# A change to a kernel

A Trainium2 kernel in raw Bass. Each change is traced through the code before it is run; then its result is given, and at the end why.

## The inputs

The reference program's inputs, by name, type and shape:

~~~text
L0_attn_hidden_states: float32 [2, 512, 512]
L0_attn_in_proj_w: float32 [18560, 512]
L0_attn_conv_w: float32 [10240, 1, 4]
L0_attn_conv_b: float32 [10240]
L0_attn_dt_bias: float32 [128]
L0_attn_D: float32 [128]
L0_attn_norm_w: float32 [8192]
L0_attn_out_proj_w: float32 [512, 8192]
L0_ffn_W_q: int32 [512, 512]
L0_ffn_scales: float32 [512, 8]
L0_ffn_zeros: float32 [512, 8]
L0_ffn_mask: int32 [512, 512]
L0_ffn_scale2: float32 [512, 1]
L0_ffn_bias: float32 [512]
L1_attn_Wq: float32 [4096, 512]
L1_attn_Wk: float32 [1024, 512]
L1_attn_Wv: float32 [1024, 512]
L1_attn_Wo: float32 [512, 4096]
L1_ffn_gate_wq: int32 [1376, 512]
L1_ffn_up_wq: int32 [1376, 512]
L1_ffn_down_wq: int32 [512, 1376]
L1_ffn_gate_scale: float32 [1376]
L1_ffn_up_scale: float32 [1376]
L1_ffn_down_scale: float32 [512]
~~~

## The kernel

This version passes the check below. Parts that the changes do not touch are left out, as marked.

~~~python
from collections import namedtuple
from contextlib import ExitStack
import concourse.bass as bass
from concourse import mybir
F32 = mybir.dt.float32
F16 = mybir.dt.float16
BF16 = mybir.dt.bfloat16
I32 = mybir.dt.int32
ALU = mybir.AluOpType
ACT = mybir.ActivationFunctionType
AX = mybir.AxisListType
P = 128
HS = 512
KT = HS // P
NB = 2
T = 512
TOK = NB * T
TT = TOK // P
CH = T // P
NG = 8
# ... lines 21 to 28 left out
def lead(words):
    return words.bitcast(BF16)[..., 1::2]
def rest(words):
    return words.bitcast(F16)[..., 0::2]
class Core:
    def __init__(self, nc, ctx):
        self.nc, self.ctx = nc, ctx
    def sb(self, name, shape, dt=F32, ctx=None):
        return (ctx or self.ctx).enter_context(self.nc.sbuf_tensor(name, shape, dt))
    def sem(self, name):
        return self.ctx.enter_context(self.nc.semaphore(name))
def product(nc, out, lhs, rhs, first, last, skip=False):
    nc.tensor.matmul(out, lhs[0], rhs[0], start=first, stop=False, skip_group_check=skip)
    nc.tensor.matmul(out, lhs[0], rhs[1], start=False, stop=False, skip_group_check=skip)
    return nc.tensor.matmul(out, lhs[1], rhs[0], start=False, stop=last, skip_group_check=skip)
# ... lines 44 to 48 left out
    gg, mm = g + m // 16, m % 16
# ... lines 50 to 71 left out
def wait(eng, sem, value):
    if not (isinstance(value, int) and value <= 0):
        eng.wait_ge(sem, value)
class Scan:
    def __init__(self, k, io, aw, ctx):
        self.k, self.nc, self.io = k, k.nc, io
        def sb(name, shape, dt=F32):
            return k.sb(name, shape, dt, ctx)
# ... lines 80 to 95 left out
        S = k.sem
# ... lines 97 to 102 left out
        self.step = S("step")
# ... lines 104 to 117 left out
    def load_wo(self, sp, g, i):
        if not (isinstance(g, int) and g * XT + i < 2):
            self.hold(sp, self.wo_ok, g * XT + (i - 1))
            self.hold(sp, self.wo_lead, g * XT + (i - 1))
        self.hold(sp, self.w_in[i], g * 48 + 32)
        sp.dma_start(self.wo[i % 2][:], self.io["w_o"][bass.ds(g, 1), i].squeeze(0)).then_inc(self.w_in[i], 16)
# ... lines 124 to 151 left out
    def project(self, w, b, bank, sem):
        k, x = self.k, slice(b * T, (b + 1) * T)
        for kt in range(KT):
            mm = product(self.nc, k.bank[bank][:, :], (lead(w[:, kt]), rest(w[:, kt])), (k.xhi[:, kt, x], k.xlo[:, kt, x]),
                         kt == 0, kt == KT - 1)
        mm.then_inc(sem, 1)
# ... lines 158 to 172 left out
def setup(k, io, sc):
    nc = k.nc
    with ExitStack() as tmp:
# ... lines 176 to 200 left out
        with nc.Block() as block:
# ... lines 202 to 242 left out
            def _(pe):
# ... lines 244 to 252 left out
                def project(q):
                    tile, bank, _ = first[q]
                    pe.wait_ge(sc.wx_ok, tile + 1)
                    sc.project(sc.wx[tile], 0, bank, sc.xp_ready)
# ... lines 257 to 288 left out
            def _(act):
# ... lines 290 to 315 left out
                def tap(q):
                    tile, bank, dst = first[q]
# ... lines 318 to 342 left out
            def _(dve):
# ... lines 344 to 371 left out
                def conv(q):
                    tile, bank, dst = first[q]
# ... lines 374 to 408 left out
class Linear:
    def __init__(self, k, io, sc, free, ctx):
        self.k, self.nc, self.io = k, k.nc, io
# ... lines 412 to 421 left out
        S = k.sem
        self.w_in, self.s2_in, self.b_in = [S(f"lin_in{i}") for i in range(KT)], S("lin_s2_in"), S("lin_b_in")
        self.made, self.split, self.b_ok, self.ones_ok = S("lin_made"), S("lin_split"), S("lin_b_ok"), S("lin_ones")
        self.ready, self.added = ([S(f"lin_{n}{b}") for b in range(NB)] for n in ("ready", "added"))
# ... lines 426 to 473 left out
        for kt in range(KT):
# ... lines 475 to 479 left out
    def add(self, dve, t, bank):
# ... lines 481 to 484 left out
def mixer(k, io, sc, aw):
    nc = k.nc
    with ExitStack() as tmp:
        def sb(name, shape, dt=F32):
            return k.sb(name, shape, dt, tmp)
        E = [sb(f"E{i}", [P, 2, CH, P]) for i in range(4)]
# ... lines 491 to 504 left out
        S = k.sem
        y_ready, st_ready, xt_ready, z_ready = S("y_ready"), S("st_ready"), S("xt_ready"), S("z_ready")
        out_half, cb_ready, bt_ready, ss_ready = S("out_half"), S("cb_ready"), S("bt_ready"), S("ss_ready")
        clip_done, exp_done, sq_done, hi_done, gz_done, bt_done = S("clip_done"), S("exp_done"), S("sq_done"), S("hi_done"), S("gz_done"), S("bt_done")
# ... lines 509 to 534 left out
        with nc.Block() as block:
# ... lines 536 to 777 left out
            def _(act):
                def decays(t):
                    act.wait_ge(sc.csr_in[t.i % 2], (t.g * 8 + (t.b * 4 + t.i // 2 + 1)) * 16)
                    for h in range(2):
                        for c in range(CH):
                            ins = nc.scalar.activation(E[t.i % 4][:, h, c], sc.csr[t.i % 2][:, h, c * P:(c + 1) * P], ACT.Relu,
                                                       scale=-1.0, bias=head(sc.cst, t, c, h))
# ... lines 785 to 879 left out
            def _(dve):
# ... lines 881 to 914 left out
                def add_output(units, b, half):
                    if half == 0:
                        dve.wait_ge(rstd_done, units)
                        dve.wait_ge(sc.resid_in, 16)
                    dve.wait_ge(out_half, units * 16 - (1 - half))
                    for c in (2 * half, 2 * half + 1):
                        add_chunk(b, c)
# ... lines 922 to 1106 left out
class LayerNorm:
    def __init__(self, k, name):
# ... lines 1109 to 1113 left out
        S = k.sem
# ... lines 1115 to 1125 left out
    def remainder(self, dve, t, bank, e):
# ... lines 1127 to 1129 left out
        self.nc.vector.tensor_tensor(self.k.xlo[:, :, s], bank[:, :].rearrange("p (i t) -> p i t", t=P),
                                     self.k.xhi[:, :, s], ALU.subtract).then_inc(self.lo, 1)
    def scale_and_shift(self, pool, t, e):
# ... lines 1133 to 1135 left out
        self.nc.gpsimd.tensor_scalar(rstd, self.mv[:, e % TT, 1:2], EPS, None, ALU.add).then_inc(self.var_eps, 1)
# ... lines 1137 to 1139 left out
        self.nc.gpsimd.tensor_scalar(self.shift[:, one], self.mv[:, e % TT, 0:1], rstd, -1.0,
                                     ALU.mult, ALU.mult).then_inc(self.shift_done, 1)
    def normalise(self, act, t, e):
        act.wait_ge(self.shift_done, e + 1)
        self.nc.scalar.activation(self.k.resid[:, t], self.k.resid[:, t], ACT.Identity, scale=self.rstd[:, e % TT:e % TT + 1],
                                  bias=self.shift[:, e % TT:e % TT + 1]).then_inc(self.normed, 1)
# ... lines 1146 to 1149 left out
    def turn(self, pe, t, bank, e):
        pe.wait_ge(self.normed, e + 1)
        for i in range(KT):
            mm = self.nc.tensor.transpose(bank[:, i * P:(i + 1) * P], self.k.resid[:, t, i * P:(i + 1) * P], self.k.ident[:])
        mm.then_inc(self.turned, 1)
THIRD_NORM, LAST_NORM = TT, 2 * TT
QH = 4
# ... lines 1157 to 1164 stand in the diff
    def __init__(self, k, io, ctx):
        self.k, self.nc, self.io = k, k.nc, io
        def sb(name, shape, dt=F32):
            return k.sb(name, shape, dt, ctx)
        self.wq, self.wkv = [sb("wq0", [P, KT, HS])], [sb("wkv0", [P, KT, 2 * P])]
        self.cos, self.sin, self.mask = sb("cos", [P, T]), sb("sin", [P, T]), sb("causal", [P, P])
        S = k.sem
# ... lines 1172 to 1174 left out
        def sb(name, shape):
            return self.k.sb(name, shape, F32, ctx)
# ... lines 1177 to 1183 left out
    def load(self, sp, g, s):
        for dst, name in ((self.wkv, "wkv"), (self.wq, "wq")):
            sp.dma_start(dst[s][:], self.io[name][bass.ds(g, 1)].squeeze(0)).then_inc(self.w_in[s], 16)
    def load_wo(self, sp, g, s):
        sp.dma_start(self.wo[s][:], self.io["wo"][bass.ds(g, 1)].squeeze(0)).then_inc(self.wo_in[s], 16)
    def load_tables(self, sp):
        for dst, name in ((self.cos, "cos"), (self.sin, "sin"), (self.mask, "causal")):
            sp.dma_start(dst[:], self.io[name]).then_inc(self.tabs_in, 16)
    def split(self, s, i):
        w = self.wkv[s][:] if i == 0 else (self.wq if i < 3 else self.wo)[s][:, 0:2] if i % 2 else (self.wq if i < 3 else self.wo)[s][:, 2:4]
        self.nc.gpsimd.tensor_tensor(rest(w), w, lead(w), ALU.subtract).then_inc(self.w_ok, 1)
# ... lines 1195 to 1205 left out
def attention(k, io, aw):
    nc = k.nc
    with ExitStack() as tmp:
        def sb(name, shape, dt=F32):
            return k.sb(name, shape, dt, tmp)
        wq, wkv, wo = aw.wq, aw.wkv, aw.wo
# ... lines 1212 to 1239 stand in the diff
            return (g * NB + b) * QH + h
        def is_last(g, b):
            return isinstance(g, int) and g == NG - 1 and b == NB - 1
        def unit_after(g, b):
            return (g, 1) if b == 0 else (g + 1, 0)
        def later(g, b, h, d):
            if h + d < QH:
                return g, b, h + d
            return None if is_last(g, b) else (*unit_after(g, b), h + d - QH)
        def ring_uses(g, b, h):
            uses = [("q", later(g, b, h, 3))] if later(g, b, h, 3) else []
            if h == 1 and not is_last(g, b):
                uses += [("k", unit_after(g, b)), ("v", unit_after(g, b))]
# ... lines 1253 to 1265 stand in the diff
                body(s, s, 0)
            with eng.Fori(1, NG // 2 - 1) as p:
                for s in range(2):
                    body(p * 2 + s, s, p)
            for s in range(2):
                body(NG - 2 + s, s, NG // 2 - 1)
# ... lines 1272 to 1288 stand in the diff
                def project(kind, bank, s, b, h):
                    x = slice(b * T, (b + 1) * T)
# ... lines 1291 to 1309 stand in the diff
                        bank, at = S_AT[i]
                        out = k.bank[bank][:, at:at + (i + 1) * P]
# ... lines 1312 to 1368 stand in the diff
                            attend(n, g, b)
# ... lines 1370 to 1376 stand in the diff
                            if is_last(g, b) and h >= 2:
                                pe.wait_ge(exp_done, NG * NB * QH)
                                ln.turn(pe, h - 2, k.bank[h], N + h - 2)
# ... lines 1380 to 1387 stand in the diff
                    if t == 1:
                        pe.wait_ge(ln.lo, N + 1)
                        ln.turn(pe, 3, k.bank[2], N + 3)
                    if t == 3:
                        pe.wait_ge(ln.lo, N + 2)
                        ln.turn(pe, 4, k.bank[3], N + 4)
                pe.wait_ge(ln.lo, N + 3)
                ln.turn(pe, 5, k.bank[4], N + 5)
            @block.scalar
# ... lines 1397 to 1446 stand in the diff
                            if later(g, b, h, 2):
                                exps(n + 2, h + 2)
                            if is_last(g, b) and h >= 1:
                                ln.normalise(act, h - 1, N + h - 1)
# ... lines 1451 to 1453 left out
                for t, bank in ((2, 4), (3, 2), (4, 3), (5, 4)):
                    if t < 5:
                        ln.normalise(act, t + 1, N + t + 1)
                    ln.leading(act, t, k.bank[bank], N + t)
# ... lines 1458 to 1480 stand in the diff
                    for i, (bank, at, blocks) in enumerate(((2, 3 * P, 1), (3, 2 * P, 2), (4, P, 1))):
                        x = k.bank[bank][:, at:at + blocks * P].rearrange("p (b t) -> p b t", t=P)
                        nc.vector.tensor_tensor(x, x, aw.mask[:].unsqueeze(1).to_broadcast([P, blocks, P]), ALU.add).then_inc(masked, 1)
                    for i in (3, 2, 0, 1):
                        bank, at = S_AT[i]
                        dve.wait_ge(masked, 3 * n + (1, 3, 2, 2)[(3, 1, 2, 0).index(i)])
                        nc.vector.tensor_reduce(mx[h % 2][:, i:i + 1], k.bank[bank][:, at:at + (i + 1) * P], AX.X,
                                                ALU.max).then_inc(max_done, 1)
                    dve.wait_ge(max_done, 4 * n + 4)
                    nc.vector.tensor_scalar(nmx[h % 2][:], mx[h % 2][:], -SCALE, None, ALU.mult).then_inc(nmax_done, 1)
                def scales(n, h):
                    dve.wait_ge(exp_done, n + 1)
# ... lines 1493 to 1519 stand in the diff
                        for h in range(QH):
                            n = item(g, b, h)
# ... lines 1522 to 1537 stand in the diff
                            nc.vector.scalar_tensor_tensor(out=olo[b][:, h], in0=k.bank[7][:, :], scalar=1.0 / P_SCALE,
                                                           in1=ohi[b][:, h], op0=ALU.mult,
                                                           op1=ALU.subtract).then_inc(pv_free, 1)
                            for i, (kind, what) in enumerate(uses):
                                if kind == "o":
                                    ahead, bank = ring(g, b, h, i)
                                    add_output(1 - b, ahead, bank, what, g * NB + b - 1)
                            if is_last(g, b):
                                ln.moments(dve, h, N + h)
                                if h >= 2:
# ... lines 1548 to 1554 stand in the diff
            @block.gpsimd
            def _(pool):
                def add_k(u, b):
                    pool.wait_ge(k_mul, 3 * u + 3)
                    nc.gpsimd.tensor_tensor(kT[:], kT[:], krot[:], ALU.add).then_inc(k_ok, 1)
                def add_q(n, h):
                    pool.wait_ge(q_mul, 3 * n + 3)
                    nc.gpsimd.tensor_tensor(qT[h % 2][:], qT[h % 2][:], qrot[h % 2][:], ALU.add).then_inc(q_ok, 1)
                def rest_of_q(n, h):
                    pool.wait_ge(q_hi, n + 1)
# ... lines 1565 to 1580 stand in the diff
                def body(g, s, p):
                    for b in range(NB):
                        for h in range(QH):
                            n = item(g, b, h)
                            if is_last(g, b) and h >= 1:
                                ln.scale_and_shift(pool, h - 1, N + h - 1)
                            if later(g, b, h, 2):
# ... lines 1588 to 1594 stand in the diff
                                add_k(g * NB + b + 1, 1 - b)
                            i = (None, None, 0, 1, 2, None, 3, 4)[QH * b + h]
                            if i is not None and not is_last(g, 1):
# ... lines 1598 to 1606 left out
                    ln.scale_and_shift(pool, t, N + t)
INTER = 1376
# ... lines 1609 to 1626 stand in the diff
        pool.wait_ge(k.ffn_in, 16 * FFN_LOADS)
    j = step // 2
    if step % 2 == 0:
        w, kt = (k.gi, j) if j < KT else (k.ui, j - KT)
        k.nc.gpsimd.tensor_copy(lead(w[:, kt]), w[:, kt]).then_inc(k.gu_ok, 1)
    else:
# ... lines 1633 to 1644 stand in the diff
        hlo = [sb(f"hlo{i}", [P, T], F16) for i in range(2)]
# ... lines 1646 to 1652 stand in the diff
        scaled, added = S("fscaled"), S("fadded")
        def tiles(eng, body):
            for b in range(NB):
# ... lines 1656 to 1660 left out
                body(b * IT + IT - 1, b, IT - 1, (IT - 1) % 2, LAST, False, True)
        def par(b, parity):
            return (b * IT + parity) % 2
# ... lines 1664 to 1669 stand in the diff
                sp.wait_ge(stored, 16 * TT)
            @block.tensor
            def _(pe):
                def gate_up(n, b, i, parity, rows):
                    x = slice(b * T, (b + 1) * T)
                    q = par(b, parity)
                    if isinstance(n, int) and n == 0:
                        pe.wait_ge(gu_ok, KT)
# ... lines 1678 to 1684 left out
                    if isinstance(n, int) and n == 0:
                        pe.wait_ge(gu_ok, 2 * KT)
# ... lines 1687 to 1693 left out
                def down(n, b, i, parity, rows, first, last):
                    q = par(b, parity)
                    if b == 0 and first:
                        pe.wait_ge(d_ok, IT)
# ... lines 1698 to 1726 left out
            def _(act):
                act.wait_ge(k.ffn_in, 16 * FFN_LOADS)
                def body(n, b, i, parity, rows, first, last):
# ... lines 1730 to 1736 left out
                    nc.scalar.activation(th[q][0:rows], k.bank[q][0:rows, :], ACT.Silu,
                                         scale=k.gs[0:rows, bass.ds(i, 1)]).then_inc(silu_done, 1)
                    act.wait_ge(h_done, n + 1)
                    nc.scalar.copy(hhi[q][0:rows], h[q][0:rows]).then_inc(hi_done, 1)
# ... lines 1741 to 1750 left out
            def _(dve):
                for t in (6, 7):
                    ln.moments(dve, t, THIRD_NORM + t)
# ... lines 1754 to 1761 stand in the diff
                    dve.wait_ge(u_ready, n + 1)
                    nc.vector.scalar_tensor_tensor(out=h[q][0:rows], in0=k.bank[2 + q][0:rows, :], scalar=sc[0:rows, bass.ds(i, 1)],
                                                   in1=th[q][0:rows], op0=ALU.mult, op1=ALU.mult).then_inc(h_done, 1)
# ... lines 1765 to 1776 stand in the diff
                        nc.vector.tensor_tensor(k.resid[:, m], k.resid[:, m], add[t][:], ALU.add).then_inc(added, 1)
                    if last and b == 0:
                        for t in range(CH):
                            scale(t)
                    if last and b:
                        for t in range(CH):
                            scale(t)
                            add_down(t)
                            dve.wait_ge(added, b * CH + t + 1)
# ... lines 1786 to 1789 left out
                    if b and isinstance(i, int) and i == 1:
                        dve.wait_ge(added, CH)
# ... lines 1792 to 1795 left out
            def _(pool):
                for t in (6, 7):
                    ln.scale_and_shift(pool, t, THIRD_NORM + t)
                def body(n, b, i, parity, rows, first, last):
                    q = par(b, parity)
                    pool.wait_ge(hi_done, n + 1)
                    nc.gpsimd.tensor_tensor(hlo[q][0:rows], h[q][0:rows], hhi[q][0:rows], ALU.subtract).then_inc(lo_done, 1)
# ... lines 1803 to 1808 left out
def program(nc, io, out):
    with ExitStack() as ctx:
        k = Core(nc, ctx)
        k.bank = [ctx.enter_context(nc.psum_tensor(f"bank{i}", [P, 512], F32)) for i in range(8)]
        k.resid = k.sb("resid", [P, TT, HS])
        k.xhi = k.sb("xhi", [P, KT, TOK], F16)
        k.xlo = k.sb("xlo", [P, KT, TOK], F16)
        k.ident = k.sb("identity", [P, P])
        k.mhalf = k.sb("mhalf", [P, 1])
        k.norms = [LayerNorm(k, f"n{b}_") for b in range(NB)]
        with ExitStack() as early:
            aw = AttentionWeights(k, io, early)
            with ExitStack() as mix:
                sc = Scan(k, io, aw, mix)
                setup(k, io, sc)
# ... lines 1824 to 1836 stand in the diff
        return np.ascontiguousarray(w.reshape(-1, n, w.shape[1]).transpose(1, 0, 2))
    inter = NG * GC
# ... lines 1839 to 1853 left out
    scaled = np.where(wavelen > low_wl, inv / 8.0, inv)
# ... lines 1855 to 1858 left out
    cos, sin = np.cos(ang).astype(np.float32), np.sin(ang).astype(np.float32)
# ... lines 1860 to 1894 left out
def kernel(**inputs):
# ... lines 1896 to 1899 left out
    arrays, io = {}, {}
    for name, a in layouts({n: np.asarray(a) for n, a in inputs.items()}).items():
        a = np.ascontiguousarray(a)
        arrays["in_" + name] = a
        io[name] = nc.dram_tensor("in_" + name, a.shape, mybir.dt.from_np(a.dtype), kind="ExternalInput").ap()
    for name in ("cs_rows", "ecs_rows"):
        io[name] = nc.dram_tensor(name, (NG, HPG, TOK), F32, kind="Internal").ap()
# ... lines 1907 to 1909 left out
~~~

## The check

Each version is built for the chip and then run in the instruction-level simulator with its race detector on. The run must end, and the outputs must be finite and agree with the reference within bounds. A version can fail by a data race, a semaphore race, a deadlock, NaN or inf, wrong values, a read of memory that it has not written, or a refusal by the build. The simulator fills memory that was never written with NaN and refuses most reads of bytes that still belong to an earlier tile. The race detector takes semaphore waits and drains, with what follows from them, as order. Queue order serves between TensorE's matmuls and transposes, except in the row-tile case below; on another engine it does not order a compute instruction's write after an earlier compute instruction's read, whatever the distance. It also counts as data races, when nothing orders them, two engines on one PSUM bank and 32-partition quadrant, reads included; two matmuls from different row tiles of one tiling mode into one bank and quadrant; and two Pool instructions in which different Q7 cores both read or both write the same 16 partitions, the cores being counted from each operand's start partition. A wait on an engine's compute instruction covers its earlier compute instructions. Most reads of SBUF or PSUM bytes last written under another tensor's name are refused, padding included.

## Change 1, to the kernel above

~~~diff
--- before.py
+++ after.py
@@ -1157,8 +1157,8 @@
 SCALE = float(P) ** -0.5
 P_OFF = [896, 1024, 512, 0]
 S_AT = [(3, 384), (4, 0), (3, 0), (2, 0)]
-T_OFF = [0, 512, 896, 1152]
-T_AT = [(5, 0), (6, 0), (5, 0), (5, 256)]
+P_BLOCKS = 20
+RING = (0, 1, 5, 6)
 W_PIECES = 5
 P_SCALE = 1024.0
 class AttentionWeights:
@@ -1212,28 +1212,28 @@
         cos, sin = aw.cos, aw.sin
         tabs_in, w_in, wo_in, w_ok = aw.tabs_in, aw.w_in, aw.wo_in, aw.w_ok
         kT = sb("kT", [P, T])
-        v = sb("v", [P, CH, P])
         qT = [sb(f"qT{i}", [P, T]) for i in range(2)]
         qrot = [sb(f"qrot{i}", [P, T]) for i in range(2)]
         krot = sb("krot", [P, T])
-        pr = [sb(f"probs{i}", [P, 1280]) for i in range(2)]
+        pr = sb("probs", [P, 1280])
         qhi, qlo = ([sb(f"q{n}{i}", [P, T], F16) for i in range(4)] for n in ("hi", "lo"))
         khi, klo = ([sb(f"k{n}{i}", [P, T], F16) for i in range(NB)] for n in ("hi", "lo"))
         vhi, vlo = ([sb(f"v{n}{i}", [P, CH, P], F16) for i in range(NB)] for n in ("hi", "lo"))
-        pthi, ptlo = sb("pthi", [P, 1280], F16), sb("ptlo", [P, 1280], F16)
+        ph = [sb(f"phalves{i}", [P, P_BLOCKS * P], F16) for i in range(2)]
+        pt = sb("pturned", [P, P_BLOCKS, P], F16)
         ohi, olo = ([sb(f"o{n}{i}", [P, QH, T], F16) for i in range(NB)] for n in ("hi", "lo"))
         mx = [sb(f"mx{i}", [P, CH]) for i in range(2)]
         nmx = [sb(f"nmx{i}", [P, CH]) for i in range(2)]
         sums = [sb(f"sums{i}", [P, CH]) for i in range(2)]
         rsum = [sb(f"rsum{i}", [P, CH]) for i in range(2)]
         S = k.sem
-        proj_ready, sc_ready, pt_ready, pv_ready = S("aproj_ready"), S("sc_ready"), S("pt_ready"), S("pv_ready")
+        proj_ready, sc_ready, pt_in, pv_ready = S("aproj_ready"), S("sc_ready"), S("pt_in"), S("pv_ready")
         proj_free, q_mul, k_mul = S("aproj_free"), S("q_mul"), S("k_mul")
-        q_ok, k_ok, v_ok = S("q_ok"), S("k_ok"), S("v_ok")
-        max_done, nmax_done, exp_done, scaled, rsum_done, norm_done = S("max_done"), S("nmax_done"), S("aexp_done"), S("sums_scaled"), S("rsum_done"), S("norm_done")
+        q_ok, k_ok = S("q_ok"), S("k_ok")
+        max_done, nmax_done, exp_done, scaled, rsum_done = S("max_done"), S("nmax_done"), S("aexp_done"), S("sums_scaled"), S("rsum_done")
         masked = S("amasked")
-        q_hi, q_lo, kv_hi, kv_lo = S("q_hi"), S("q_lo"), S("kv_hi"), S("kv_lo")
-        pt_hi, pt_lo = S("pt_hi"), S("pt_lo")
+        q_hi, q_lo, kv_hi, k_lo, v_lo = S("q_hi"), S("q_lo"), S("kv_hi"), S("k_lo"), S("v_lo")
+        p_hi, p_lo, step = S("p_hi"), S("p_lo"), S("att_step")
         ohi_done, pv_free, added = S("ohi_done"), S("pv_free"), S("att_added")
         ln, N = k.norms[0], THIRD_NORM
         def item(g, b, h):
@@ -1253,13 +1253,18 @@
             if not (isinstance(g, int) and g == 0 and b == 0):
                 uses += [("o", h)]
             return uses
-        EVAC = ((5, 0, 512), (6, 512, 384), (5, 896, 384))
+        def leading_blocks(h, i):
+            return ph[h % 2][:].rearrange("p (b t) -> p b t", t=P)[:, i + 1:6 * i + 2:5, :]
+        def probs(i):
+            return pr[:, P_OFF[i]:P_OFF[i] + (i + 1) * P].rearrange("p (b t) -> p b t", t=P)
         PRO = 5
         def ring(g, b, h, i):
             ahead = sum(len(ring_uses(g, b, x)) for x in range(h)) + i
             if not (isinstance(g, int) and g == 0 and b == 0):
                 ahead -= QH
-            return (g * NB + b) * 10 + (PRO + ahead), (PRO + ahead) % 2
+            return (g * NB + b) * 10 + (PRO + ahead), k.bank[RING[(b * 10 + PRO + ahead) % 4]]
+        def ring_free(pe, ahead):
+            wait(pe, proj_free, ahead - 3)
         LAST_OUT = (NG * NB - 1) * 10 + (PRO - QH) + 5
         def pairs(eng, body):
             for s in range(2):
@@ -1272,17 +1277,31 @@
         with nc.Block() as block:
             @block.sync
             def _(sp):
+                def turn(n, h):
+                    sp.wait_ge(p_lo, n + 1)
+                    sp.sem_inc(step, 1)
+                    if not (isinstance(n, int) and n == 0):
+                        sp.wait_ge(pv_ready, n)
+                        sp.sem_inc(step, 1)
+                    sp.dma_start_transpose(out=pt[:], in_=ph[h % 2][:]).then_inc(pt_in, 16)
                 aw.load_wo(sp, 0, 0)
                 aw.load(sp, 1, 1)
                 aw.load_wo(sp, 1, 1)
-                load_swiglu(k, io, sp)
+                turn(0, 0)
                 def body(g, s, p):
-                    if not (isinstance(g, int) and g in (0, NG - 1)):
-                        sp.wait_ge(proj_ready, ring(g, 0, QH - 1, 1)[0] + 1)
-                        aw.load_wo(sp, g + 1, 1 - s)
-                    if not (isinstance(g, int) and g >= NG - 2):
-                        sp.wait_ge(proj_ready, ring(g, 1, 0, 0)[0] + 1)
-                        aw.load(sp, g + 2, s)
+                    for b in range(NB):
+                        for h in range(QH):
+                            n = item(g, b, h)
+                            if later(g, b, h, 1):
+                                turn(n + 1, h + 1)
+                            if isinstance(g, int) and g < 2:
+                                load_swiglu(k, io, sp, n)
+                            if b == 0 and h == QH - 1 and not (isinstance(g, int) and g in (0, NG - 1)):
+                                sp.wait_ge(proj_ready, ring(g, 0, QH - 1, 1)[0] + 1)
+                                aw.load_wo(sp, g + 1, 1 - s)
+                            if b == 1 and h == 0 and not (isinstance(g, int) and g >= NG - 2):
+                                sp.wait_ge(proj_ready, ring(g, 1, 0, 0)[0] + 1)
+                                aw.load(sp, g + 2, s)
                 pairs(sp, body)
             @block.tensor
             def _(pe):
@@ -1291,19 +1310,19 @@
                     if kind in "qk":
                         for kt in range(KT):
                             w = wq[s][:, kt, h * P:(h + 1) * P] if kind == "q" else wkv[s][:, kt, 0:P]
-                            mm = product(nc, k.bank[bank][:, :], (lead(w), rest(w)), (k.xhi[:, kt, x], k.xlo[:, kt, x]),
+                            mm = product(nc, bank[:, :], (lead(w), rest(w)), (k.xhi[:, kt, x], k.xlo[:, kt, x]),
                                          kt == 0, kt == KT - 1)
                     else:
                         for t in range(CH):
                             x = slice(b * T + t * P, b * T + (t + 1) * P)
                             for kt in range(KT):
                                 w = wkv[s][:, kt, P:2 * P]
-                                mm = product(nc, k.bank[bank][:, t * P:(t + 1) * P], (k.xhi[:, kt, x], k.xlo[:, kt, x]),
+                                mm = product(nc, bank[:, t * P:(t + 1) * P], (k.xhi[:, kt, x], k.xlo[:, kt, x]),
                                              (lead(w), rest(w)), kt == 0, kt == KT - 1)
                     mm.then_inc(proj_ready, 1)
                 def scores(n, g, b, h, first=False):
                     pe.wait_ge(q_lo, n + 1)
-                    pe.wait_ge(kv_lo, 2 * (g * NB + b) + 1)
+                    pe.wait_ge(k_lo, (g * NB + b) + 1)
                     if not first:
                         pe.wait_ge(exp_done, n)
                     for i in (3, 2, 0, 1):
@@ -1312,57 +1331,43 @@
                         q, ks = slice(i * P, (i + 1) * P), slice(0, (i + 1) * P)
                         mm = product(nc, out, (qhi[h % 4][:, q], qlo[h % 4][:, q]), (khi[b][:, ks], klo[b][:, ks]), True, True)
                     mm.then_inc(sc_ready, 1)
-                def turn(n, h, js, last_use):
-                    pe.wait_ge(norm_done, n + 1)
-                    if last_use is not None:
-                        pe.wait_ge(pt_lo, last_use)
-                    for j in js:
-                        bank, at = T_AT[j]
-                        for i in range(j, CH):
-                            mm = nc.tensor.transpose(k.bank[bank][:, at + (i - j) * P:at + (i - j + 1) * P],
-                                                     pr[h % 2][:, P_OFF[i] + j * P:P_OFF[i] + (j + 1) * P], k.ident[:])
-                    mm.then_inc(pt_ready, 1)
                 def attend(n, g, b):
                     pe.wait_ge(pv_free, n + 1)
+                    pe.wait_ge(v_lo, (g * NB + b) + 1)
+                    pe.wait_ge(pt_in, 16 * n + 16)
                     for j in range(CH):
-                        pe.wait_ge(pt_lo, 3 * n + min(j, 2) + 1)
-                        if j == 0:
-                            pe.wait_ge(kv_lo, 2 * (g * NB + b) + 2)
-                        ps = slice(T_OFF[j], T_OFF[j] + T - j * P)
-                        mm = product(nc, k.bank[7][:, j * P:T], (vhi[b][:, j], vlo[b][:, j]), (pthi[:, ps], ptlo[:, ps]),
-                                     j == 0, j == CH - 1)
+                        out = k.bank[7][:, j * P:T].rearrange("p (i t) -> p i t", t=P)
+                        mm = product(nc, out, (vhi[b][:, j], vlo[b][:, j]),
+                                     (pt[:, 6 * j + 1:5 * j + 5], pt[:, 6 * j:16 + j:5]), j == 0, j == CH - 1)
                     mm.then_inc(pv_ready, 1)
                 def output(b, bank, s, t):
                     for h in range(QH):
                         x = slice(t * P, (t + 1) * P)
                         w = wo[s][:, h]
-                        mm = product(nc, k.bank[bank][:, :], (ohi[b][:, h, x], olo[b][:, h, x]), (lead(w), rest(w)),
+                        mm = product(nc, bank[:, :], (ohi[b][:, h, x], olo[b][:, h, x]), (lead(w), rest(w)),
                                      h == 0, h == QH - 1)
                     mm.then_inc(proj_ready, 1)
                 pe.wait_ge(w_ok, 1)
                 for i, (kind, h) in enumerate((("k", 0), ("v", 0), ("q", 0), ("q", 1), ("q", 2))):
                     if i >= 2:
                         pe.wait_ge(w_ok, 3)
-                        pe.wait_ge(proj_free, i - 1)
-                    project(kind, i % 2, 0, 0, h)
+                    ring_free(pe, i)
+                    project(kind, k.bank[RING[i % 4]], 0, 0, h)
                 scores(0, 0, 0, 0, first=True)
                 scores(1, 0, 0, 1)
                 def body(g, s, p):
                     for b in range(NB):
                         for h in range(QH):
                             n = item(g, b, h)
-                            turn(n, h, [0], None)
-                            turn(n, h, [1], None)
                             uses = ring_uses(g, b, h)
                             for i, (kind, what) in enumerate(uses):
                                 ahead, bank = ring(g, b, h, i)
                                 if kind == "o":
                                     continue
-                                pe.wait_ge(proj_free, ahead - 1)
+                                ring_free(pe, ahead)
                                 gg, bb = what[0], what[1]
                                 pe.wait_ge(w_ok, W_PIECES * gg + (3 if kind == "q" else 1))
                                 project(kind, bank, s if b == 0 or bb == 1 else 1 - s, bb, what[2] if kind == "q" else 0)
-                            turn(n, h, [2, 3], 3 * n + 1)
                             m = later(g, b, h, 2)
                             if m:
                                 scores(item(*m), *m)
@@ -1370,7 +1375,7 @@
                             for i, (kind, what) in enumerate(uses):
                                 if kind == "o":
                                     ahead, bank = ring(g, b, h, i)
-                                    pe.wait_ge(proj_free, ahead - 1)
+                                    ring_free(pe, ahead)
                                     if what == 0:
                                         pe.wait_ge(w_ok, W_PIECES * (g + b))
                                     output(1 - b, bank, s if b else 1 - s, what)
@@ -1380,8 +1385,8 @@
                 pairs(pe, body)
                 pe.wait_ge(pv_free, NG * NB * QH + 1)
                 for t in range(CH):
-                    ahead, bank = LAST_OUT + t, (LAST_OUT + t) % 2
-                    pe.wait_ge(proj_free, ahead - 1)
+                    ahead, bank = LAST_OUT + t, k.bank[RING[(LAST_OUT + t) % 4]]
+                    ring_free(pe, ahead)
                     output(1, bank, (NG - 1) % 2, t)
                     if t == 0:
                         ln.turn(pe, 2, k.bank[4], N + 2)
@@ -1397,50 +1402,48 @@
             def _(act):
                 def exps(n, h):
                     act.wait_ge(nmax_done, n + 1)
+                    wait(act, p_lo, n)
                     for i in (3, 2, 0, 1):
                         bank, at = S_AT[i]
-                        ins = nc.scalar.activation(pr[h % 2][:, P_OFF[i]:P_OFF[i] + (i + 1) * P], k.bank[bank][:, at:at + (i + 1) * P],
+                        ins = nc.scalar.activation(pr[:, P_OFF[i]:P_OFF[i] + (i + 1) * P], k.bank[bank][:, at:at + (i + 1) * P],
                                                    ACT.Exp, bias=nmx[h % 2][:, i:i + 1], scale=SCALE,
                                                    accum_out=sums[h % 2][:, i:i + 1])
                     ins.then_inc(exp_done, 1)
-                def normalise(n, h):
+                def leading_p(n, h):
                     act.wait_ge(exp_done, n + 1)
                     act.wait_ge(rsum_done, n + 1)
+                    wait(act, pt_in, 16 * n - 16)
                     for i in range(CH):
-                        s = slice(P_OFF[i], P_OFF[i] + (i + 1) * P)
-                        ins = nc.scalar.activation(pr[h % 2][:, s], pr[h % 2][:, s], ACT.Copy, scale=rsum[h % 2][:, i:i + 1])
-                    ins.then_inc(norm_done, 1)
+                        nc.scalar.activation(leading_blocks(h, i), probs(i), ACT.Copy,
+                                             scale=rsum[h % 2][:, i:i + 1]).then_inc(p_hi, 1)
                 def leading_q(n, h):
                     act.wait_ge(q_ok, n + 1)
                     nc.scalar.copy(qhi[h % 4][:], qT[h % 2][:]).then_inc(q_hi, 1)
                 def leading_k(u, b):
                     act.wait_ge(k_ok, u + 1)
                     nc.scalar.copy(khi[b][:], kT[:]).then_inc(kv_hi, 1)
-                def leading_v(u, b):
-                    act.wait_ge(v_ok, u + 1)
-                    nc.scalar.copy(vhi[b][:], v[:]).then_inc(kv_hi, 1)
+                def leading_v(u, b, ahead, bank):
+                    act.wait_ge(proj_ready, ahead + 1)
+                    nc.scalar.copy(vhi[b][:], bank[:, :].rearrange("p (t d) -> p t d", d=P)).then_inc(kv_hi, 1)
                 leading_k(0, 0)
+                leading_v(0, 0, 1, k.bank[RING[1]])
                 leading_q(0, 0)
-                leading_v(0, 0)
                 leading_q(1, 1)
                 exps(0, 0)
                 leading_q(2, 2)
-                normalise(0, 0)
+                leading_p(0, 0)
                 exps(1, 1)
                 def body(g, s, p):
                     for b in range(NB):
                         for h in range(QH):
                             n = item(g, b, h)
-                            for u, (bank, at, size) in enumerate(EVAC):
-                                if u == 2 and later(g, b, h, 1):
-                                    normalise(n + 1, h + 1)
-                                act.wait_ge(pt_ready, 3 * n + u + 1)
-                                nc.scalar.copy(pthi[:, at:at + size], k.bank[bank][:, 0:size]).then_inc(pt_hi, 1)
+                            if later(g, b, h, 1):
+                                leading_p(n + 1, h + 1)
                             if later(g, b, h, 3):
                                 leading_q(n + 3, h + 3)
                             if h == 1 and not is_last(g, b):
                                 leading_k(g * NB + b + 1, 1 - b)
-                                leading_v(g * NB + b + 1, 1 - b)
+                                leading_v(g * NB + b + 1, 1 - b, *ring(g, b, h, 2))
                             act.wait_ge(pv_ready, n + 1)
                             nc.scalar.activation(ohi[b][:, h], k.bank[7][:, :], ACT.Copy,
                                                  scale=1.0 / P_SCALE).then_inc(ohi_done, 1)
@@ -1458,23 +1461,24 @@
             @block.vector
             def _(dve):
                 def rotate(dst, rot, bank, sem, before):
-                    b = k.bank[bank]
-                    nc.vector.tensor_tensor(dst[:], b[:, :], cos[:], ALU.mult).then_inc(sem, 1)
-                    nc.vector.tensor_tensor(rot[0:64], b[64:P, :], sin[0:64], ALU.mult).then_inc(sem, 1)
-                    nc.vector.tensor_tensor(rot[64:P], b[0:64, :], sin[64:P], ALU.mult).then_inc(sem, 1)
+                    nc.vector.tensor_tensor(dst[:], bank[:, :], cos[:], ALU.mult).then_inc(sem, 1)
+                    nc.vector.tensor_tensor(rot[0:64], bank[64:P, :], sin[0:64], ALU.mult).then_inc(sem, 1)
+                    nc.vector.tensor_tensor(rot[64:P], bank[0:64, :], sin[64:P], ALU.mult).then_inc(sem, 1)
                     dve.wait_ge(sem, before + 3)
                     dve.sem_inc(proj_free, 1)
                 def serve(kind, ahead, bank, n, u, b, h):
                     dve.wait_ge(proj_ready, ahead + 1)
                     if kind == "k" and not (isinstance(u, int) and u == 0):
-                        dve.wait_ge(kv_lo, 2 * u)
+                        dve.wait_ge(k_lo, u)
                     if kind == "q":
                         rotate(qT[h % 2], qrot[h % 2], bank, q_mul, 3 * n)
                     elif kind == "k":
                         rotate(kT, krot, bank, k_mul, 3 * u)
                     else:
-                        nc.vector.tensor_copy(v[:], k.bank[bank][:, :].rearrange("p (t d) -> p t d", d=P)).then_inc(v_ok, 1)
-                        dve.wait_ge(v_ok, u + 1)
+                        dve.wait_ge(kv_hi, 2 * u + 2)
+                        nc.vector.tensor_tensor(vlo[b][:], bank[:, :].rearrange("p (t d) -> p t d", d=P), vhi[b][:],
+                                                ALU.subtract).then_inc(v_lo, 1)
+                        dve.wait_ge(v_lo, u + 1)
                         dve.sem_inc(proj_free, 1)
                 def maxima(n, h):
                     dve.wait_ge(sc_ready, n + 1)
@@ -1493,27 +1497,30 @@
                     nc.vector.tensor_scalar(sums[h % 2][:], sums[h % 2][:], 1.0 / P_SCALE, None, ALU.mult).then_inc(scaled, 1)
                     dve.wait_ge(scaled, n + 1)
                     nc.vector.reciprocal(rsum[h % 2][:], sums[h % 2][:]).then_inc(rsum_done, 1)
-                def rest_of_p(n, u):
-                    bank, at, size = EVAC[u]
-                    dve.wait_ge(pt_hi, 3 * n + u + 1)
-                    nc.vector.tensor_tensor(ptlo[:, at:at + size], k.bank[bank][:, 0:size], pthi[:, at:at + size],
-                                            ALU.subtract).then_inc(pt_lo, 1)
+                def rest_of_p(n, h):
+                    for i in range(CH):
+                        dve.wait_ge(p_hi, 4 * n + i + 1)
+                        out = ph[h % 2][:, 5 * i * P:(6 * i + 1) * P].rearrange("p (b t) -> p b t", t=P)
+                        ins = nc.vector.scalar_tensor_tensor(out=out, in0=probs(i), scalar=rsum[h % 2][:, i:i + 1],
+                                                             in1=leading_blocks(h, i), op0=ALU.mult, op1=ALU.subtract)
+                    ins.then_inc(p_lo, 1)
                 def add_output(b, ahead, bank, t, u):
                     dve.wait_ge(proj_ready, ahead + 1)
                     tile = k.resid[:, CH * b + t]
-                    nc.vector.tensor_tensor(tile, k.bank[bank][:, :], tile, ALU.add).then_inc(added, 1)
+                    nc.vector.tensor_tensor(tile, bank[:, :], tile, ALU.add).then_inc(added, 1)
                     dve.wait_ge(added, u * CH + (t + 1))
                     dve.sem_inc(proj_free, 1)
                 dve.sem_inc(pv_free, 1)
                 dve.wait_ge(tabs_in, 48)
-                serve("k", 0, 0, 0, 0, 0, 0)
-                serve("v", 1, 1, 0, 0, 0, 0)
+                serve("k", 0, k.bank[RING[0]], 0, 0, 0, 0)
+                serve("v", 1, k.bank[RING[1]], 0, 0, 0, 0)
                 for h in range(3):
                     if h == 2:
                         dve.wait_ge(q_lo, 1)
-                    serve("q", 2 + h, h % 2, h, 0, 0, h)
+                    serve("q", 2 + h, k.bank[RING[(2 + h) % 4]], h, 0, 0, h)
                 maxima(0, 0)
                 scales(0, 0)
+                rest_of_p(0, 0)
                 maxima(1, 1)
                 def body(g, s, p):
                     for b in range(NB):
@@ -1522,16 +1529,17 @@
                             uses = ring_uses(g, b, h)
                             if later(g, b, h, 1):
                                 scales(n + 1, h + 1)
-                            for u in range(2):
-                                rest_of_p(n, u)
                             for i, (kind, what) in enumerate(uses):
                                 ahead, bank = ring(g, b, h, i)
                                 if kind == "q":
                                     dve.wait_ge(q_lo, n + 2)
                                     serve(kind, ahead, bank, n + 3, 0, what[1], what[2])
-                                elif kind != "o":
+                            if later(g, b, h, 1):
+                                rest_of_p(n + 1, h + 1)
+                            for i, (kind, what) in enumerate(uses):
+                                ahead, bank = ring(g, b, h, i)
+                                if kind in "kv":
                                     serve(kind, ahead, bank, 0, g * NB + b + 1, what[1], 0)
-                            rest_of_p(n, 2)
                             if later(g, b, h, 2):
                                 maxima(n + 2, h + 2)
                             dve.wait_ge(ohi_done, n + 1)
@@ -1548,7 +1556,7 @@
                                     ln.remainder(dve, h - 2, k.bank[h], N + h - 2)
                 pairs(dve, body)
                 for t in range(CH):
-                    add_output(1, LAST_OUT + t, (LAST_OUT + t) % 2, t, NG * NB - 1)
+                    add_output(1, LAST_OUT + t, k.bank[RING[(LAST_OUT + t) % 4]], t, NG * NB - 1)
                     if t < 2:
                         ln.moments(dve, CH + t, N + CH + t)
                     ln.remainder(dve, 2 + t, k.bank[(4, 2, 3, 4)[t]], N + 2 + t)
@@ -1565,16 +1573,12 @@
                     nc.gpsimd.tensor_tensor(qlo[h % 4][:], qT[h % 2][:], qhi[h % 4][:], ALU.subtract).then_inc(q_lo, 1)
                 def rest_of_k(u, b):
                     pool.wait_ge(kv_hi, 2 * u + 1)
-                    nc.gpsimd.tensor_tensor(klo[b][:], kT[:], khi[b][:], ALU.subtract).then_inc(kv_lo, 1)
-                def rest_of_v(u, b):
-                    pool.wait_ge(kv_hi, 2 * u + 2)
-                    nc.gpsimd.tensor_tensor(vlo[b][:], v[:], vhi[b][:], ALU.subtract).then_inc(kv_lo, 1)
+                    nc.gpsimd.tensor_tensor(klo[b][:], kT[:], khi[b][:], ALU.subtract).then_inc(k_lo, 1)
                 add_k(0, 0)
                 add_q(0, 0)
                 rest_of_k(0, 0)
                 rest_of_q(0, 0)
                 add_q(1, 1)
-                rest_of_v(0, 0)
                 rest_of_q(1, 1)
                 add_q(2, 2)
                 aw.split_first_wo(pool)
@@ -1588,7 +1592,6 @@
                                 rest_of_q(n + 2, h + 2)
                             if h == 2 and not is_last(g, b):
                                 rest_of_k(g * NB + b + 1, 1 - b)
-                                rest_of_v(g * NB + b + 1, 1 - b)
                             if later(g, b, h, 3):
                                 add_q(n + 3, h + 3)
                             if h == 1 and not is_last(g, b):
@@ -1609,18 +1612,20 @@
 IT = (INTER + P - 1) // P
 LAST = INTER - (IT - 1) * P
 H_SCALE = 16.0
-def load_swiglu(k, io, sp):
-    for kt in range(KT):
-        sp.dma_start(k.gi[:, kt], io["gate_w"][:, kt]).then_inc(k.ffn_in, 16)
-        sp.dma_start(k.ui[:, kt], io["up_w"][:, kt]).then_inc(k.ffn_in, 16)
-    full = (IT - 1) * P
-    sp.dma_start(k.di[:, 0:IT - 1], io["down_w"][0:full].rearrange("(t p) n -> p t n", p=P)).then_inc(k.ffn_in, 16)
-    sp.dma_start(k.di[0:LAST, IT - 1], io["down_w"][full:INTER]).then_inc(k.ffn_in, 16)
-    for dst, name in ((k.gs, "gate_s"), (k.us, "up_s")):
-        sp.dma_start(dst[:, 0:IT - 1], io[name]).then_inc(k.ffn_in, 16)
-        sp.dma_start(dst[0:LAST, IT - 1:IT], io[name + "_last"]).then_inc(k.ffn_in, 16)
-    sp.dma_start(k.dscale[:], io["down_s"].partition_broadcast(P)).then_inc(k.ffn_in, 16)
-FFN_LOADS = 2 * KT + 2 + 4 + 1
+FFN_LOADS = 2 * KT + 6 + 4
+def load_swiglu(k, io, sp, n):
+    if n < 2 * KT:
+        dst, name = ((k.gi, "gate_w"), (k.ui, "up_w"))[n % 2]
+        sp.dma_start(dst[:, n // 2], io[name][:, n // 2]).then_inc(k.ffn_in, 16)
+    elif n < 2 * KT + 5:
+        t = (n - 2 * KT) * 2
+        sp.dma_start(k.di[:, t:t + 2], io["down_w"][t * P:(t + 2) * P].rearrange("(t p) n -> p t n", p=P)).then_inc(k.ffn_in, 16)
+    elif n == 2 * KT + 5:
+        sp.dma_start(k.di[0:LAST, IT - 1], io["down_w"][(IT - 1) * P:INTER]).then_inc(k.ffn_in, 16)
+    elif n == 2 * KT + 6:
+        for dst, name in ((k.gs, "gate_s"), (k.us, "up_s")):
+            sp.dma_start(dst[:, 0:IT - 1], io[name]).then_inc(k.ffn_in, 16)
+            sp.dma_start(dst[0:LAST, IT - 1:IT], io[name + "_last"]).then_inc(k.ffn_in, 16)
 FFN_STEPS = 4 * QH
 def convert_swiglu(k, pool, step):
     if step == 0:
@@ -1633,12 +1638,12 @@
         for i in range(j * 2 * IT // FFN_STEPS, (j + 1) * 2 * IT // FFN_STEPS):
             rows = P if i < IT - 1 else LAST
             k.nc.gpsimd.tensor_copy(lead(k.di[0:rows, i]), k.di[0:rows, i]).then_inc(k.d_ok, 1)
-def swiglu(k, out):
+def swiglu(k, io, out):
     nc = k.nc
     with ExitStack() as tmp:
         def sb(name, shape, dt=F32):
             return k.sb(name, shape, dt, tmp)
-        sc = sb("u_scale", [P, IT])
+        sc, dscale = sb("u_scale", [P, IT]), sb("dscale", [P, HS])
         th = [sb(f"th{i}", [P, T]) for i in range(2)]
         h = [sb(f"h{i}", [P, T]) for i in range(2)]
         hhi = [sb(f"hhi{i}", [P, T], F16) for i in range(2)]
@@ -1646,7 +1651,7 @@
         add = [sb(f"down{i}", [P, HS]) for i in range(CH)]
         ln = k.norms[0]
         S = k.sem
-        stored = S("stored")
+        stored, dscale_in = S("stored"), S("dscale_in")
         gu_ok, d_ok, scales = k.gu_ok, k.d_ok, S("scales")
         g_ready, u_ready, d_ready = S("g_ready"), S("u_ready"), S("d_ready")
         silu_done, h_done, hi_done, lo_done = S("fsilu_done"), S("h_done"), S("fhi_done"), S("flo_done")
@@ -1664,6 +1669,7 @@
         with nc.Block() as block:
             @block.sync
             def _(sp):
+                sp.dma_start(dscale[:], io["down_s"].partition_broadcast(P)).then_inc(dscale_in, 16)
                 for t in range(TT):
                     sp.wait_ge(ln.normed, LAST_NORM + t + 1)
                     sp.dma_start(out[:, t], k.resid[:, t]).then_inc(stored, 16)
@@ -1754,8 +1760,7 @@
                 dve.wait_ge(k.ffn_in, 16 * FFN_LOADS)
                 for s, rows in ((slice(0, IT - 1), P), (slice(IT - 1, IT), LAST)):
                     nc.vector.tensor_scalar(sc[0:rows, s], k.us[0:rows, s], 1.0 / H_SCALE, None, ALU.mult).then_inc(scales, 1)
-                nc.vector.tensor_scalar(k.dscale[:], k.dscale[:], H_SCALE, None, ALU.mult).then_inc(scales, 1)
-                dve.wait_ge(scales, 3)
+                dve.wait_ge(scales, 2)
                 def body(n, b, i, parity, rows, first, last):
                     q = par(b, parity)
                     dve.wait_ge(silu_done, n + 1)
@@ -1765,12 +1770,15 @@
                     if first and b == 0:
                         for t in (6, 7):
                             ln.remainder(dve, t, k.bank[t], THIRD_NORM + t)
+                        dve.wait_ge(dscale_in, 16)
+                        nc.vector.tensor_scalar(dscale[:], dscale[:], H_SCALE, None, ALU.mult).then_inc(scales, 1)
+                        dve.wait_ge(scales, 3)
                     def scale(t):
                         m = b * CH + t
                         dve.wait_ge(d_ready, m + 1)
                         if b:
                             dve.wait_ge(added, m - CH + 1)
-                        nc.vector.tensor_tensor(add[t][:], k.bank[4 + t][:, :], k.dscale[:], ALU.mult).then_inc(scaled, 1)
+                        nc.vector.tensor_tensor(add[t][:], k.bank[4 + t][:, :], dscale[:], ALU.mult).then_inc(scaled, 1)
                     def add_down(t):
                         m = b * CH + t
                         dve.wait_ge(scaled, m + 1)
@@ -1824,13 +1832,13 @@
                 mixer(k, io, sc, aw)
             k.gi, k.ui = (k.sb(n, [P, KT, INTER], I32, early) for n in ("gi", "ui"))
             k.di = k.sb("di", [P, IT, HS], I32, early)
-            k.gs, k.us, k.dscale = (k.sb(n, [P, m], F32, early) for n, m in (("gs", IT), ("us", IT), ("dscale", HS)))
+            k.gs, k.us = (k.sb(n, [P, IT], F32, early) for n in ("gs", "us"))
             k.ffn_in = k.sem("ffn_in")
             k.gu_ok, k.d_ok = k.sem("gu_ok"), k.sem("d_ok")
             with ExitStack() as att:
                 aw.other_buffers(att)
                 attention(k, io, aw)
-            swiglu(k, out)
+            swiglu(k, io, out)
 def layouts(i):
     import numpy as np
     def rows(w, n=P):
~~~

### Trace

1. Hunks in order.
 - Constants: `T_OFF`, `T_AT` go; `P_BLOCKS = 20`, `RING = (0, 1, 5, 6)` come.
 - Buffers: `v`, `pthi`, `ptlo` and one `probs` go. `ph` (two, [128, 2560] fp16) and `pt` ([128, 20, 128] fp16) come.
 - Semaphores: `pt_ready`, `v_ok`, `norm_done`, `kv_lo`, `pt_hi`, `pt_lo` go; `pt_in`, `k_lo`, `v_lo`, `p_hi`, `p_lo`, `step` come.
 - `ring` now spans four banks.
 - SP: `turn` by DMA transpose, with the FFN loads spread over items.
 - PE: `turn` goes; `attend` reads `pt`.
 - ACT: `leading_p`, and `leading_v` from PSUM.
 - DVE: `rest_of_p`, and `serve("v")` writing `vlo`.
 - Pool: `rest_of_v` goes.
 - FFN: `load_swiglu` by item; `dscale` moves into `swiglu`.

2. Layout of `ph`. `leading_blocks(h, i)` takes blocks i+1 : 6i+2 : 5. For i=0 that is 1:2:5, block 1. For i=1, 2:8:5 gives 2, 7. For i=2, 3:14:5 gives 3, 8, 13. For i=3, 4:20:5 gives 4, 9, 14, 19. Block (i, j) sits at i+1+5j. The remainder goes to 5i .. 6i inclusive: i=0 gives 0; i=1 gives 5, 6; i=2 gives 10, 11, 12; i=3 gives 15 to 18. Block (i, j) sits at 5i+j. The union is 0; 1; 2, 7; 3, 8, 13; 4, 9, 14, 19; 5, 6; 10 to 12; 15 to 18, which is all of 0 to 19, each once. No byte of the transpose source is unwritten.

3. Reads in `attend`. Leading blocks for j run `6j+1:5j+5`: j=0 gives 1..4 (i=0..3); j=1 gives 7, 8, 9 (i=1..3); j=2 gives 13, 14; j=3 gives 19. These match i+1+5j. The remainder runs `6j:16+j:5`: j=0 gives 0, 5, 10, 15; j=1 gives 6, 11, 16; j=2 gives 12, 17; j=3 gives 18. These match 5i+j. Sizes agree with `out`, (4−j) blocks of 128. Moving data is 16-bit with at most 512 columns. The stops all lie within 20. Values are consistent.

4. The transpose: `out=pt[:]` [128, 20, 128] from `ph` [128, 2560]. It requires SP or ACT, a 2-byte dtype, an SBUF destination, a partition count that is a multiple of 16, and 32-byte alignment. SP issues fp16 into SBUF with 128 partitions, and block starts are 256-byte multiples. Is the 3-D output form `out[p, b, t] = in[t, b*128+p]` accepted? The shape is the natural one for a 2560-by-128 result folded into 128 partitions; the Trainium skill does not say how the builder checks it. Only SP transposes, so there is no second transposing stream.

5. Order around `pt`. `turn(n+1)` waits `p_lo >= n+2` and `pv_ready >= n+1`, so the attention of n has read `pt` before it is overwritten. DMA n wrote `pt` earlier; PE waited `pt_in >= 16n+16` before the matmul that raised `pv_ready`, so the write-after-write order follows. One transpose is in flight at a time, because the next waits on `pv_ready`, so the wait on `pt_in` is unambiguous.

 What is `sem_inc(step, 1)` between waits? It sits on SP alone and nothing printed waits on it, so it cannot be a semaphore race.

6. Writers of `ph[h % 2]`. `leading_p(n)` waits `pt_in >= 16n-16`, meaning transposes 0..n−2 are complete, so slot n%2 has been read. DVE's remainder for n waits `p_hi >= 4n+i+1`, which follows ACT's wait. For i=0 `p_hi` is 4n+1; the transpose waits `p_lo >= n+1`, carried by the last DVE instruction, and a wait covers earlier ones. That covers ACT's writes through the DVE waits.

7. `pr` is now single. `exps(n)` waits `p_lo >= n`, so the remainder of item n−1 is finished, and ACT's own reads of n−1 precede it through `p_hi`. `leading_p(n)` waits `exp_done >= n+1`. DVE reads `probs(i)` after `p_hi`. For n=0 the helper skips the wait. Order on ACT is `leading_p(0)`, `exps(1)`, then in the body at n `leading_p(n+1)`, ..., `exps(n+2)`. `exps(n+2)` needs `p_lo >= n+2`, which DVE supplies in `rest_of_p(n+1)` of the same item. `sums` and `rsum` alternate; `scales(n+1)` waits `exp_done >= n+2`. Is `rsum[h%2]` rewritten at n+2 while ACT reads it at n? `scales(n+2)` follows `exp_done >= n+3`, from `exps(n+2)`, behind `p_lo >= n+2`, which covers `rest_of_p(n)` and its `p_hi` waits. Ordered.

8. Ring arithmetic. `(b*10+PRO+ahead) % 4`, while the true index is unit*10+..., with unit = g*NB+b; g contributes 20g, a multiple of 4. The bank agrees with the semaphore index. Startup gives 0..4 on banks 0, 1, 5, 6, 0. `ring_free(pe, 4)` waits `proj_free >= 1`; index a needs a−4 freed, count a−3. Correct if frees run in index order. On DVE, item n serves q first, then k and v, then o, which is the order of `ring_uses`. LAST_OUT = 15*10+1+5 = 156. Unit (7,1) starts with PRO+ahead = 5−4 = 1. Its uses are h=0: q, o; h=1..3: o only (h=0 with d=3 stays within QH), five in all, ahead 151..155. LAST_OUT follows. Banks 156..159 take ring slots 0..3.

9. Bank collisions. Scores use 2, 3, 4; attend uses 7; the ring uses 0, 1, 5, 6. Last-unit `ln.turn(pe, h-2, k.bank[h])` uses banks 2 and 3, then 4, 2, 3, 4, outside the ring. Does `leading_v` on ACT meet DVE on one bank? DVE waits `kv_hi >= 2u+2` before touching the v bank; at u=0, `kv_hi` is 1 for K and 2 for V. Pool no longer reads v.

 `kv_hi` order: ACT issues `leading_k` then `leading_v`, so 2u+1 means K and 2u+2 means both.

10. Deadlock at h=1. PE at n projects q, k, v: the k use needs ring slots freed up to ahead−3, hence earlier outputs and q served. DVE in item n (h=1) does `scales(n+1)`, q, `rest_of_p(n+1)`, k, v, `maxima`. V waits for `leading_v` on ACT, which lies after `leading_p(n+1)`, `leading_q(n+3)` and `leading_k`. `leading_q` waits `q_ok >= n+4`: Pool's `add_q(n+3)` after DVE's q. `leading_k` waits `k_ok`, from `add_k` after k's DVE rotation. DVE issues k before v. No cycle there. `leading_p(n+1)` needs `scales(n+1)`, already issued, and `pt_in >= 16n`, from the previous turn.

 V's index is `ring(g, b, h, 2)`, third of q, k, v, o: at h=1, later by 3 is the next unit, present since not last. Correct. PE order in one item is q, k, v, scores(n+2), attend(n), o. `scores(n+2)` waits `q_lo >= n+3` and `exp_done >= n+2`. Attend waits `pt_in` n, which needed `p_lo >= n+1`, done an item earlier. SP's `turn(n+1)` waits `pv_ready >= n+1`. SP's later wait in the same item, at h=3 b=0, is on `proj_ready` of `ring(g,0,3,1)`, which is [q, o] at h=3, available in that item. At b=1, h=0 it is q of that item, which PE projects before attend. SP is not blocking anything beyond.

11. K overwrites. `serve("k", u)` waits `k_lo >= u`: Pool's `rest_of_k` of u−1. Has ACT read `kT`? `rest_of_k` waits `kv_hi >= 2u+1`, after that copy. The `klo`/`khi` pair for unit u+1 overwrites slot 1−b, used by scores of unit u−1. ACT's `leading_k` at h=1 follows `k_ok`, from Pool's `add_k` after `k_mul`, from DVE behind `proj_ready`, a PE completion after old scores on PE. For `vhi[1-b]`: last attend of unit u−1 precedes on PE the v projection whose `proj_ready` ACT waits for. `vlo` likewise through DVE's wait.

12. `leading_v(0,0)` now sits before `leading_q(0,0)` on ACT. DVE serves k, then v (waits `kv_hi >= 2`), then q. ACT's `leading_k` needs `k_ok`, Pool's `add_k` after `k_mul` 3. `add_k` is first on Pool, so no cycle. PE issues k and v with `w_ok >= 1`. Startup q1 is index 3, bank 6, with no free wait. Fine. DVE's q for h=2 waits `q_lo >= 1`, which comes from Pool after ACT.

13. PSUM reads with two inputs. `vlo` takes one PSUM input and one SBUF input. Rotation passes a `bank` object directly. All ring users now receive handles: `add_output(1 - b, ahead, bank, ...)`, `serve`, `project`, `output`, `leading_v`. Consistent.

14. FFN loads. FFN_LOADS = 8+6+4 = 18. Items with g<2 give n = 0..15: 0..7 eight loads, 8..12 five pairs covering tiles 0..9, 13 the last tile, 14 four loads. IT = 11, LAST = 96, so tiles 0..9 are full. Total 8+5+1+4 = 18. `n` is an int there, because `body(s, s, 0)` passes ints; for `p` the guard `isinstance(g, int)` skips. g = 6, 7 fail `g < 2`. Pool waits the full 16*18 before converting; the loads finish in groups 0 and 1 of SP. Where conversion starts is not printed; the call's group condition is left out. Suppose it starts at unit 0: Pool at step 0 would wait for loads issued up to item 14.

15. That would close a cycle: SP's load for item 14 follows `turn(15)`, which needs items 0..13 finished, yet those need Pool. The Pool lines that choose the step are omitted; `FFN_STEPS = 4 * QH` = 16 and `step == 0` come from code the diff does not alter. The mapping `(None, None, 0, 1, 2, None, 3, 4)` is for `W_PIECES`, not FFN steps. The start group is undecided by printed lines.

16. `dscale` in `swiglu`: SP DMA, then DVE waits `dscale_in >= 16` at the first body, multiplies, and waits `scales >= 3`. `scale(t)` runs only at `last`. The wait `scales >= 2` covers `sc`. Removing one [128, 512] fp32 from `early` and adding it to `swiglu` is neutral for that phase. Does the first DMA overwrite attention's freed bytes? The attention Block ends before the next Block begins.

17. Space in attention: removed v 2 KiB, probs 5 KiB, `pthi`/`ptlo` 5 KiB, `dscale` 2 KiB, total 14 KiB. Added `ph` 10 KiB and `pt` 5 KiB, total 15 KiB. Growth is 1 KiB; the base total cannot be formed.

18. Forecast: a pass is more likely than not. The riskiest new access is the transpose rewriting `pt`, closed by `sp.wait_ge(pv_ready, n)`. Remaining risk lies in the builder's view of the transpose, the 1 KiB of growth, and the unseen Pool start group, where a hang would be the form of failure.

Verdict before the run: it passes the check (chance of passing: 67 in 100).

### Result

The version passed the check. It also gave the right result on a Trainium2 chip.

## Why change 1 passed

A near version deadlocked:

~~~text
DeadlockException: Deadlock detected!
simulate(): machine quiescent with 30 timeline(s) still parked — deadlock:
  core 0 I-13460: parked on SemWait { wait: SyncWait { sync_type: semaphore, id: 217, ant_name: Some("q_ok"), wait_mode: sem_ge_imm, wait_value: Some(1), wait_reg: None }, receive_overhead_ns: 8 }
  core 0 I-14525: parked on SemWait { wait: SyncWait { sync_type: semaphore, id: 227, ant_name: Some("kv_hi"), wait_mode: sem_ge_imm, wait_value: Some(2), wait_reg: None }, receive_overhead_ns: 7 }
[cut]
~~~

From that version to this one:

~~~diff
--- before.py
+++ after.py
@@ -1427,6 +1427,6 @@
                     nc.scalar.copy(vhi[b][:], bank[:, :].rearrange("p (t d) -> p t d", d=P)).then_inc(kv_hi, 1)
                 leading_k(0, 0)
+                leading_v(0, 0, 1, k.bank[RING[1]])
                 leading_q(0, 0)
-                leading_v(0, 0, 1, k.bank[RING[1]])
                 leading_q(1, 1)
                 exps(0, 0)
~~~

The place most easily broken is the start of the scalar queue. V no longer has its own fp32 buffer: DVE's `serve("v", ...)` now waits `dve.wait_ge(kv_hi, 2 * u + 2)` before it subtracts `vhi` from the bank, so it needs ACT's `leading_v` first. At u = 0 that wait is for 2; `leading_k(0, 0)` supplies 1 and `leading_v(0, 0, 1, k.bank[RING[1]])` the second.

DVE serves k, v, then q. `leading_q(0, 0)` waits `q_ok` at 1, which Pool's `add_q(0, 0)` gives only after `q_mul` reaches 3, and DVE raises `q_mul` after the v service. So `leading_v` must precede `leading_q` on ACT. Here it does, and it needs only `proj_ready` at 2, which PE reaches by projecting k and v with no ring wait.

The near version has the two lines the other way round. Its message shows one instruction parked on `q_ok` at 1 (likely ACT's `leading_q`) and one on `kv_hi` at 2 (likely DVE's v service), which is this cycle. The message names semaphores and values, not engines. The rule is the code's own: each engine stays at its wait until the count is met.

In the loop, DVE serves q before v and Pool issues `add_q(n + 3, h + 3)` before `add_k`, so `leading_q` ahead of `leading_v` closes no cycle there.

The trace in hindsight. Step 15 is short by one: `turn(15)` waits `pv_ready` at 15, so it needs the attention of items 0..14, not only 0..13; its argument is unchanged. Step 12 decided it: "DVE serves k, then v (waits `kv_hi >= 2`), then q", with `leading_v(0,0)` ahead of `leading_q(0,0)`; that is the order the near version breaks. Step 10 closed the same question inside the loop. Step 18 named another access, the rewrite of `pt`, as the riskiest; its guard `sp.wait_ge(pv_ready, n)` does hold.

The result settles three doubts: the folded transpose output in step 4 builds and gives right values, on the chip too; the 1 KiB growth in step 17 fits; and the cycle feared in step 15 does not occur. Steps 15 and 17 rested on left-out lines: the Pool lines that choose the conversion step, and the base space total.

To carry over. When a buffer is removed so that one engine must wait for another engine's copy out of PSUM, trace the prologue's order on both queues: the copy must not stand behind a wait that only the waiting engine's later work can meet.
